# A change to a kernel

A Trainium2 kernel in raw Bass. Each change is traced through the code before it is run; then its result is given, and at the end why.

## The inputs

From the reference program:

~~~python
kernel_name = 'mk_vit_tower_d1_tok_img512_r4_0f24f9'
~~~

The reference program's inputs, by name, type and shape:

~~~text
x: float32 [64, 3, 196, 196]
L0_tok_W: float32 [128, 588]
L0_tok_b: float32 [128]
L0_tok_token: float32 [1, 128]
L0_tok_pos: float32 [197, 128]
L0_attn_Wk: float32 [128, 128]
L0_attn_bk: float32 [128]
L0_attn_Wv: float32 [128, 128]
L0_attn_bv: float32 [128]
L0_attn_Wq: float32 [128, 128]
L0_attn_bq: float32 [128]
L0_attn_Wo: float32 [128, 128]
L0_attn_bo: float32 [128]
L0_ffn_r_w1: float32 [128, 32]
L0_ffn_r_b1: float32 [32]
L0_ffn_r_w2: float32 [32, 3]
L0_ffn_r_b2: float32 [3]
L0_ffn_wq0: float32 [128, 128]
L0_ffn_wk0: float32 [128, 128]
L0_ffn_wv0: float32 [128, 128]
L0_ffn_wo0: float32 [128, 128]
L0_ffn_wq1: float32 [128, 128]
L0_ffn_wk1: float32 [128, 64]
L0_ffn_wv1: float32 [128, 64]
L0_ffn_wo1: float32 [128, 128]
L0_ffn_wq2: float32 [128, 128]
L0_ffn_wk2: float32 [128, 16]
L0_ffn_wv2: float32 [128, 16]
L0_ffn_wo2: float32 [128, 128]
~~~

## The kernel

This version passes the check below. Parts that the changes do not touch are left out, as marked.

~~~python
from contextlib import ExitStack
import concourse.bass as bass
from concourse import mybir
B, C, H, P, D = 64, 3, 196, 14, 128
N = H // P
S = N * N + 1
T = (S + 1) // 2
SP = 2 * T
IN = C * P * P
HEADS, DK = 8, 16
KV = (8, 4, 1)
ROWS = C * P
SHIFTS = 3
STEPS = (P + SHIFTS - 1) // SHIFTS
KROWS = SHIFTS * ROWS
WIDE = (N - 1) * P + STEPS
LR, DECAY, EPS = 0.1, 0.9, 1e-05
RING = 4
SPLIT = 4
BIAS_ROW = 96
CHUNK = 2 * SP
F32 = mybir.dt.float32
F32R = mybir.dt.float32r
I32 = mybir.dt.int32
ALU = mybir.AluOpType
ACT = mybir.ActivationFunctionType
AX = mybir.AxisListType
class Image:
    def __init__(self, round_, ring):
        self.round, self.ring = round_, ring
    @property
    def i(self):
        return self.round * RING + self.ring
    def back(self, lag):
        return Image(self.round + (self.ring - lag) // RING, (self.ring - lag) % RING)
    def exists(self):
        return not isinstance(self.round, int) or 0 <= self.i < B
    def has(self, earlier):
        return not isinstance(self.round, int) or self.i >= earlier
def run_slots(engine, slot, lag):
    for n in range(2 * RING):
        slot(Image(n // RING, n % RING))
    with engine.Fori(2, B // RING) as turn:
        for u in range(RING):
            slot(Image(turn, u))
    for n in range(B, B + lag):
        slot(Image(n // RING, n % RING))
def two(ap):
    return ap.rearrange("p (t e) -> p t e", t=2)
def prepare(nc, keep, ins):
    with ExitStack() as ctx:
        sb = lambda name, shape, dt=F32: ctx.enter_context(nc.sbuf_tensor(name, shape, dt))
        sem = lambda name: ctx.enter_context(nc.semaphore(name))
# ... lines 54 to 62 left out
        ps = ctx.enter_context(nc.psum_tensor("prep_ps", [128, 8, 512], F32))
# ... lines 64 to 83 left out
        block = ctx.enter_context(nc.Block())
        @block.sync
        def _(sp):
            for to, of in loads:
                sp.dma_start(to, of).then_inc(loaded, 16)
            sp.wait_ge(loaded, 16 * len(loads))
        @block.gpsimd
        def _(pool):
            ident = keep["ident"]
            nc.gpsimd.memset(ident[:, :], 0.0).then_inc(pool_step, 1)
            nc.gpsimd.iota(steps_i[:, :], pattern=[[1, SP]], base=-1, channel_multiplier=-1).then_inc(pool_step, 1)
            nc.gpsimd.memset(base_t[:, :], DECAY).then_inc(pool_step, 1)
            nc.gpsimd.memset(keep["half"][:, :], -0.5).then_inc(pool_step, 1)
            pool.wait_ge(pool_step, 4)
            nc.gpsimd.affine_select(out=ident[:, :], in_=ident[:, :], compare_op=ALU.not_equal, fill=1.0, base=0,
                                    pattern=[[-1, 128]], channel_multiplier=1).then_inc(pool_step, 1)
            nc.gpsimd.tensor_copy(steps_f[:, :], steps_i[:, :]).then_inc(pool_step, 1)
            pool.wait_ge(pool_step, 6)
            nc.gpsimd.tensor_tensor(power[:, :], base_t[:, :], steps_f[:, :], ALU.pow).then_inc(pool_step, 1)
            pool.wait_ge(pool_step, 7)
            nc.gpsimd.tensor_scalar(power[:, :], power[:, :], LR, None, ALU.mult).then_inc(pool_step, 1)
            pool.wait_ge(pool_step, 8)
            nc.gpsimd.affine_select(out=keep["mask"][:, 0:SP], in_=power[:, :], compare_op=ALU.is_ge, fill=0.0,
                                    base=-1, pattern=[[1, SP]], channel_multiplier=-1).then_inc(pool_step, 1)
            pool.wait_ge(pool_step, 9)
            nc.gpsimd.tensor_copy(keep["mask"][:, SP:SP + T], keep["mask"][:, 0:T]).then_inc(pool_step, 1)
        @block.vector
        def _(dve):
            nc.vector.memset(w_perm[:, :, :], 0.0).then_inc(dve_step, 1)
            dve.wait_ge(dve_step, 1)
            dve.wait_ge(loaded, 16 * len(loads))
            for g in range(SHIFTS):
                for s in range(STEPS):
                    if g * STEPS + s < P:
                        src = w_rows[:, :].rearrange("h (r j) -> h r j", j=P)[:, :, g * STEPS + s]
                        last = nc.vector.tensor_copy(w_perm[:, s, g * ROWS:(g + 1) * ROWS], src)
            last.then_inc(dve_step, 1)
            nc.vector.tensor_copy(bv_wide[:, :], bv_col[:, :].to_broadcast([D, T])).then_inc(dve_step, 1)
            for i, n in enumerate(KV):
                rep = HEADS // n
                sets = keep["sets"][:, i * 4 * D:(i + 1) * 4 * D].rearrange("p (w e) -> p w e", w=4)
                nc.vector.tensor_copy(sets[:, 0, :].rearrange("p (d h) -> p d h", d=DK),
                                      raw[i][0][:, :].rearrange("p (h d) -> p d h", d=DK))
                for g in range(rep):
                    nc.vector.tensor_copy(
                        sets[:, 1, :].rearrange("p (d r g) -> p d r g", d=DK, g=rep)[:, :, :, g],
                        raw[i][1][:, :].rearrange("p (r d) -> p d r", d=DK))
                    nc.vector.tensor_copy(
                        sets[:, 2, :].rearrange("p (r g d) -> p r g d", d=DK, g=rep)[:, :, g, :],
                        raw[i][2][:, :].rearrange("p (r d) -> p r d", d=DK))
                last = nc.vector.tensor_copy(sets[:, 3, :], raw[i][3][:, :])
            last.then_inc(dve_step, 1)
            dve.wait_ge(pe_step, 1)
            nc.vector.tensor_scalar(keep["add_t"][:, 1:S], ps[:, 6, 1:S], b_col[:, :], None, ALU.add)
            nc.vector.tensor_tensor(keep["add_t"][:, 0:1], ps[:, 6, 0:1], token_col[:, :], ALU.add).then_inc(dve_step, 1)
        @block.tensor
        def _(pe):
            pe.wait_ge(pool_step, 10)
            pe.wait_ge(dve_step, 3)
            pe.wait_ge(loaded, 16 * len(loads))
            ident = keep["ident"]
            nc.tensor.transpose(ps[:, 6, 0:T], pos_rows[:, 0, :], ident[0:T, 0:T])
            nc.tensor.transpose(ps[:, 6, T:S], pos_rows[0:S - T, 1, :], ident[0:S - T, 0:S - T]).then_inc(pe_step, 1)
            nc.tensor.transpose(ps[:, 5, 0:D], wv[:, :], ident[:, :]).then_inc(pe_step, 1)
            for s in range(STEPS):
                last = nc.tensor.transpose(ps[:, s, 0:D], w_perm[:, s, :], ident[:, :])
            last.then_inc(pe_step, 1)
            pe.wait_ge(act_step, 1)
            nc.tensor.matmul(ps[:, 7, 0:D], wv_t[:, :], wo[:, :], start=True, stop=True).then_inc(pe_step, 1)
            pe.wait_ge(act_step, 3)
            nc.tensor.matmul(ps[0:T, 7, 0:D], bv_wide[:, :], wo[:, :], start=True, stop=True).then_inc(pe_step, 1)
        @block.scalar
        def _(act):
            act.wait_ge(pe_step, 2)
            nc.scalar.activation(wv_t[:, :], ps[:, 5, 0:D], ACT.Copy).then_inc(act_step, 1)
            act.wait_ge(pe_step, 3)
            nc.scalar.activation(keep["w_tok"][:, :, :], ps[:, 0:STEPS, 0:D], ACT.Copy).then_inc(act_step, 1)
            act.wait_ge(pe_step, 4)
            nc.scalar.activation(keep["wvo"][:, :], ps[:, 7, 0:D], ACT.Copy).then_inc(act_step, 1)
            act.wait_ge(pe_step, 5)
            nc.scalar.activation(keep["bvo"][:, 0, :], ps[0:T, 7, 0:D], ACT.Copy)
            nc.scalar.activation(keep["bvo"][:, 1, :], ps[0:T, 7, 0:D], ACT.Copy).then_inc(act_step, 1)
def first(nc, keep, image):
    with ExitStack() as ctx:
        sb = lambda name, shape, dt=F32: ctx.enter_context(nc.sbuf_tensor(name, shape, dt))
        sem = lambda name: ctx.enter_context(nc.semaphore(name))
        ident, add_t, x2t, h1, sums = (keep[k] for k in ("ident", "add_t", "x2t", "h1", "sums"))
# ... lines 171 to 181 left out
        ps = ctx.enter_context(nc.psum_tensor("ps", [128, 8, 512], F32))
        TOK, ROW, XT1, QK, VV, SC, OUT, XT2 = range(8)
# ... lines 184 to 188 left out
        qk_done, v_done, qk_ready, v_ready = (sem(x) for x in ("qk_done", "v_done", "qk_ready", "v_ready"))
# ... lines 190 to 192 left out
        IMG_DMAS = 16 * SHIFTS * C
        LAG = 6
        block = ctx.enter_context(nc.Block())
        def h1_of(b):
            return two(h1[:, bass.ds(b.i * 2 * D, 2 * D)])
        @block.sync
        def _(sp):
            sp.wait_ge(set_up, 1)
            def slot(b):
                if not b.exists():
                    return
                if b.has(RING):
                    sp.wait_ge(patches_done, b.i - RING + 1)
                for g in range(SHIFTS):
                    for c in range(C):
                        x0 = g * STEPS
                        cols = min(WIDE, H - x0)
                        src = image[bass.ds(b.i, 1), c, :, x0:x0 + cols].rearrange("a (i p) w -> (a p) i w", p=P)
                        r0 = g * ROWS + c * P
                        sp.dma_start(img[b.ring][r0:r0 + P, :, 0:cols], src).then_inc(img_in[b.ring], 16)
            run_slots(sp, slot, 0)
# ... lines 214 to 366 left out
        @block.gpsimd
        def _(pool):
            def slot(n):
                b = n.back(5)
                if b.exists():
                    pool.wait_ge(var2_done, b.i + 1)
                    nc.gpsimd.tensor_tensor(rstd2[:, :], var2[:, :], keep["half"][:, :], ALU.pow).then_inc(rstd2_done, 1)
                b = n.back(1)
                if b.exists():
                    pool.wait_ge(var1_done, b.i + 1)
                    nc.gpsimd.tensor_tensor(rstd1[:, :], var1[:, :], keep["half"][:, :], ALU.pow).then_inc(rstd1_done, 1)
            run_slots(pool, slot, LAG)
        @block.scalar
        def _(act):
            act.wait_ge(set_up, 1)
            def slot(n):
                b = n.back(6)
                if b.exists():
                    act.wait_ge(turned2, b.i + 1)
                    nc.scalar.activation(x2t[:, bass.ds(b.i * SP, S)], ps[:, XT2, 0:S], ACT.Copy,
                                         accum_out=sums[:, bass.ds(b.i, 1)]).then_inc(x2t_ready, 1)
                b = n.back(3)
                if b.exists():
                    act.wait_ge(qk_done, b.i + 1)
                    if b.has(1):
                        act.wait_ge(scores_done, b.i)
                    nc.scalar.activation(qkt[:, 0, :], ps[:, QK, 0:SP], ACT.Identity, bias=keep["bq"][:, :])
                    nc.scalar.activation(qkt[:, 1, :], ps[:, QK, SP:2 * SP], ACT.Identity,
                                         bias=keep["bk"][:, :]).then_inc(qk_ready, 1)
                b = n.back(2)
                if b.exists():
                    act.wait_ge(turned1, b.i + 1)
                    if b.has(1):
                        act.wait_ge(v_done, b.i)
                    nc.scalar.activation(x1t[:, 0:S], ps[:, XT1, 0:S], ACT.Copy).then_inc(x1t_ready, 1)
            run_slots(act, slot, LAG)
def route(nc, keep):
    with ExitStack() as ctx:
        sb = lambda name, shape, dt=F32: ctx.enter_context(nc.sbuf_tensor(name, shape, dt))
        sem = lambda name: ctx.enter_context(nc.semaphore(name))
        HID, K = D // 4, len(KV)
        mean = sb("mean", [D, B])
        hidden = sb("hidden", [HID, B])
        logits, e, prob = sb("logits", [B, K]), sb("e", [B, K]), sb("prob_r", [B, K])
        nmax, total, rtotal = sb("nmax", [B, 1]), sb("total", [B, 1]), sb("rtotal", [B, 1])
        best12, not0, is2 = sb("best12", [B, 1]), sb("not0", [B, 1]), sb("is2", [B, 1])
        choice = sb("choice_col", [B, 128])
        ps = ctx.enter_context(nc.psum_tensor("route_ps", [128, 3, 512], F32))
        v, p, a = sem("route_v"), sem("route_p"), sem("route_a")
        block = ctx.enter_context(nc.Block())
        @block.vector
        def _(dve):
            nc.vector.memset(choice[:, :], 0.0)
            nc.vector.tensor_scalar(mean[:, :], keep["sums"][:, :], 1.0 / S, None, ALU.mult).then_inc(v, 1)
            dve.wait_ge(p, 1)
            nc.vector.tensor_scalar(hidden[:, :], ps[0:HID, 0, 0:B], keep["r_b1"][:, :], 0.0,
                                    ALU.add, ALU.max).then_inc(v, 1)
            dve.wait_ge(p, 2)
            nc.vector.tensor_tensor(logits[:, :], ps[0:B, 1, 0:K], keep["r_b2"][:, :], ALU.add).then_inc(v, 1)
            dve.wait_ge(v, 3)
            nc.vector.tensor_reduce(nmax[:, :], logits[:, :], AX.X, ALU.max, negate=True).then_inc(v, 1)
            dve.wait_ge(a, 1)
            nc.vector.reciprocal(rtotal[:, :], total[:, :]).then_inc(v, 1)
            dve.wait_ge(v, 5)
            nc.vector.tensor_scalar(prob[:, :], e[:, :], rtotal[:, :], None, ALU.mult).then_inc(v, 1)
            dve.wait_ge(v, 6)
            nc.vector.tensor_tensor(best12[:, :], prob[:, 1:2], prob[:, 2:3], ALU.max)
            nc.vector.tensor_tensor(is2[:, :], prob[:, 2:3], prob[:, 1:2], ALU.is_gt).then_inc(v, 1)
            dve.wait_ge(v, 7)
            nc.vector.tensor_tensor(not0[:, :], prob[:, 0:1], best12[:, :], ALU.is_lt).then_inc(v, 1)
            dve.wait_ge(v, 8)
            nc.vector.tensor_scalar(choice[:, 0:1], is2[:, :], 1.0, not0[:, :], ALU.add, ALU.mult).then_inc(v, 1)
            dve.wait_ge(p, 3)
            nc.vector.tensor_copy(keep["choice"][:, :], ps[0:1, 2, 0:B]).then_inc(v, 1)
        @block.scalar
        def _(act):
            act.wait_ge(v, 4)
            nc.scalar.activation(e[:, :], logits[:, :], ACT.Exp, bias=nmax[:, :], accum_out=total[:, :]).then_inc(a, 1)
        @block.tensor
        def _(pe):
            pe.wait_ge(v, 1)
            nc.tensor.matmul(ps[0:HID, 0, 0:B], keep["r_w1"][:, :], mean[:, :], start=True, stop=True).then_inc(p, 1)
            pe.wait_ge(v, 2)
            nc.tensor.matmul(ps[0:B, 1, 0:K], hidden[:, :], keep["r_w2"][:, :], start=True, stop=True).then_inc(p, 1)
            pe.wait_ge(v, 9)
            nc.tensor.transpose(ps[:, 2, 0:B], choice[:, :], keep["ident"][0:B, 0:B]).then_inc(p, 1)
def second(nc, keep, out):
    with ExitStack() as ctx:
        sb = lambda name, shape, dt=F32: ctx.enter_context(nc.sbuf_tensor(name, shape, dt))
        sem = lambda name: ctx.enter_context(nc.semaphore(name))
        ident, x2t, h1 = (keep[k] for k in ("ident", "x2t", "h1"))
        x_in = [sb(f"x_in{j}", [D, SP]) for j in range(RING)]
        w_in = [sb(f"w_in{j}", [D, 4, D]) for j in range(RING)]
        q_stack = [sb(f"q_stack{j}", [BIAS_ROW + 2, HEADS, SP], F32R) for j in range(RING)]
        k_stack = [sb(f"k_stack{j}", [BIAS_ROW + 2, HEADS, SP], F32R) for j in range(RING)]
        qk_hi = [sb(f"qk_hi{j}", [D, 2 * SP], F32R) for j in range(2)]
        qk_lo = [sb(f"qk_lo{j}", [D, 2 * SP], F32R) for j in range(2)]
        v_ones = [sb(f"v_ones{j}", [T, 2, HEADS, 2 * DK]) for j in range(2)]
        top = sb("top", [T, 2, HEADS])
        top_halves = sb("top_halves", [T, 2, 128])
        top_rows = [sb(f"top_rows{j}", [2 * HEADS, SP], F32R) for j in range(2)]
        prob = sb("prob", [T, 4, CHUNK])
# ... lines 469 to 473 left out
        ps = ctx.enter_context(nc.psum_tensor("ps2", [128, 8, 512], F32))
        QK, VT, M0, E0, MIX, FIN = 0, 1, 2, 4, 6, 7
        set_up = sem("set_up2")
        x_loaded = [sem(f"x_loaded{j}") for j in range(RING)]
        w_loaded = [sem(f"w_loaded{j}") for j in range(RING)]
        stacked = [sem(f"stacked{j}") for j in range(RING)]
        top_in = [sem(f"top_in{j}") for j in range(RING)]
        stored = [sem(f"stored{j}") for j in range(RING)]
        qk_done, hi_ready, lo_ready = sem("qk_done2"), sem("hi_ready"), sem("lo_ready")
        v_done, v_ready = sem("v_done2"), sem("v_ready2")
        m_done, m_read, top_done, split_hi, split_done = (sem(x) for x in ("m_done", "m_read", "top_done", "split_hi", "split_done"))
        top_turned, top_ready = sem("top_turned"), sem("top_ready")
        e_done, exp_done, pv_done = sem("e_done"), sem("exp_done"), sem("pv_done")
        mix_ready, mix_rowed, rsum_done, mixed_ready = (sem(x) for x in ("mix_ready", "mix_rowed", "rsum_done", "mixed_ready"))
        mixed_turned, mixed_t_ready, fin_done, h2_ready = (sem(x) for x in ("mixed_turned", "mixed_t_ready", "fin_done", "h2_ready"))
        STACK_DMAS = 16 * 2 * SPLIT
        LAG = 3
        block = ctx.enter_context(nc.Block())
        def keys(kt):
            return T if kt == 0 else S - T
        @block.sync
        def _(sp):
            sp.wait_ge(set_up, 1)
            def fetch(b):
                choice = sp.value_load(keep["choice"][0:1, bass.ds(b.i, 1)], min_val=0, max_val=len(KV) - 1)
                first_column = sp.snap(choice * 4 * D)
                if b.has(RING):
                    sp.wait_ge(v_done, b.i - RING + 1)
                sp.dma_start(x_in[b.ring][:, :], x2t[:, bass.ds(b.i * SP, SP)]).then_inc(x_loaded[b.ring], 16)
                if b.has(RING):
                    sp.wait_ge(fin_done, b.i - RING + 1)
                sp.dma_start(w_in[b.ring][:, :, :].rearrange("p w e -> p (w e)"),
                             keep["sets"][:, bass.ds(first_column, 4 * D)]).then_inc(w_loaded[b.ring], 16)
            def slot(n):
                b = n
                if b.exists():
                    fetch(b)
                    sp.wait_ge(hi_ready, b.i + 1)
                    hi, lo = qk_hi[b.ring % 2], qk_lo[b.ring % 2]
                    for half, qs, ks in ((hi, (0, 1), (0, 2)), (lo, (2, 3), (1, 3))):
                        if half is lo:
                            sp.wait_ge(lo_ready, b.i + 1)
                        for to, at, groups in ((q_stack, 0, qs), (k_stack, SP, ks)):
                            for s in groups:
                                sp.dma_start(to[b.ring][s * DK:(s + 1) * DK, :, :].bitcast(F32),
                                             half[:, at:at + SP].bitcast(F32)).then_inc(stacked[b.ring], 16)
                b = n.back(1)
                if b.exists():
                    sp.wait_ge(top_ready, b.i + 1)
                    sp.dma_start(q_stack[b.ring][BIAS_ROW:BIAS_ROW + 2, :, :].bitcast(F32),
                                 top_rows[b.ring % 2][:, :].bitcast(F32)).then_inc(top_in[b.ring], 16)
                b = n.back(3)
                if b.exists():
                    sp.wait_ge(h2_ready, b.i + 1)
                    for t in range(2):
                        sp.dma_start(out[bass.ds(b.i, 1), t * T:t * T + keys(t), :].rearrange("a s e -> (a s) e"),
                                     h2[b.ring % 2][0:keys(t), t, :]).then_inc(stored[b.ring], 16)
            run_slots(sp, slot, LAG)
            for j in range(RING):
                sp.wait_ge(stored[j], 32 * B // RING)
        @block.tensor
        def _(pe):
            pe.wait_ge(set_up, 1)
            def project_qk(b):
                pe.wait_ge(x_loaded[b.ring], 16 * (b.round + 1))
                pe.wait_ge(w_loaded[b.ring], 16 * (b.round + 1))
                if b.has(1):
                    pe.wait_ge(lo_ready, b.i)
                nc.tensor.matmul(ps[:, QK, 0:SP], w_in[b.ring][:, 0, :], x_in[b.ring][:, :], start=True, stop=True)
                nc.tensor.matmul(ps[:, QK, SP:2 * SP], w_in[b.ring][:, 1, :], x_in[b.ring][:, :],
                                 start=True, stop=True).then_inc(qk_done, 1)
            def project_v(b):
                if b.has(1):
                    pe.wait_ge(top_ready, b.i)
                for t in range(2):
                    last = nc.tensor.matmul(ps[0:T, VT, t * D:(t + 1) * D], x_in[b.ring][:, t * T:(t + 1) * T],
                                            w_in[b.ring][:, 2, :], start=True, stop=True)
                last.then_inc(v_done, 1)
            def max_scores(b, c):
                if c == 0:
                    pe.wait_ge(stacked[b.ring], STACK_DMAS * (b.round + 1))
                if b.has(1) or c >= 2:
                    pe.wait_ge(m_read, 8 * b.i + c - 1)
                qt = c // 4
                for j in range(2):
                    h = 2 * (c % 4) + j
                    last = nc.tensor.matmul(ps[0:T, M0 + c % 2, j * SP:(j + 1) * SP],
                                            q_stack[b.ring][0:BIAS_ROW, h, qt * T:(qt + 1) * T],
                                            k_stack[b.ring][0:BIAS_ROW, h, :], start=True, stop=True)
                last.then_inc(m_done, 1)
            def key_scores(b, c):
                if c == 0:
                    pe.wait_ge(top_in[b.ring], 16 * (b.round + 1))
                if b.has(1) or c >= 2:
                    pe.wait_ge(exp_done, 8 * b.i + c - 1)
                kt = (c // 2) % 2
                for j in range(2):
                    h = 4 * (c // 4) + 2 * (c % 2) + j
                    last = nc.tensor.matmul(ps[0:T, E0 + c % 2, j * SP:(j + 1) * SP],
                                            k_stack[b.ring][:, h, kt * T:(kt + 1) * T],
                                            q_stack[b.ring][:, h, :], start=True, stop=True)
                last.then_inc(e_done, 1)
            def mix_values(b, g, kt):
                if g == 0 and kt == 0:
                    pe.wait_ge(v_ready, b.i + 1)
                    if b.has(1):
                        pe.wait_ge(mix_ready, b.i)
                pe.wait_ge(exp_done, 8 * b.i + 4 * g + 2 * kt + 2)
                for j in range(4):
                    c = 4 * g + 2 * kt + j // 2
                    last = nc.tensor.matmul(ps[32 * j:32 * j + 32, MIX, g * SP:(g + 1) * SP],
                                            v_ones[b.ring % 2][0:keys(kt), kt, 4 * g + j, :],
                                            prob[0:keys(kt), c % 4, (j % 2) * SP:(j % 2 + 1) * SP],
                                            start=(kt == 0), stop=(kt == 1))
                last.then_inc(pv_done, 1)
            def turn_top(b):
                pe.wait_ge(split_done, b.i + 1)
                pe.wait_ge(v_ready, b.i + 1)
                for t in range(2):
                    last = nc.tensor.transpose(ps[:, VT, t * T:(t + 1) * T], top_halves[:, t, :], ident[0:T, 0:T])
                last.then_inc(top_turned, 1)
            def row_mix(b):
                pe.wait_ge(mix_ready, b.i + 1)
                if b.has(1):
# ... lines 598 to 602 left out
                last.then_inc(mix_rowed, 1)
            def turn_mixed(b):
                pe.wait_ge(mixed_ready, b.i + 1)
                for t in range(2):
                    last = nc.tensor.transpose(ps[:, FIN, t * T:(t + 1) * T], mixed[:, t, :], ident[0:T, 0:T])
                last.then_inc(mixed_turned, 1)
            def project_out(b):
                pe.wait_ge(mixed_t_ready, b.i + 1)
                for t in range(2):
                    last = nc.tensor.matmul(ps[0:T, FIN, t * D:(t + 1) * D], mixed_t[:, t * T:(t + 1) * T],
                                            w_in[b.ring][:, 3, :], start=True, stop=True)
                last.then_inc(fin_done, 1)
            def slot(n):
                now, maxed, mixing, ending = n, n.back(1), n.back(2), n.back(3)
                plan = [
                    (project_qk, now), (max_scores, maxed, 0), (max_scores, maxed, 1),
                    (key_scores, mixing, 0), (key_scores, mixing, 1), (max_scores, maxed, 2),
                    (row_mix, ending), (max_scores, maxed, 3), (key_scores, mixing, 2), (key_scores, mixing, 3),
                    (max_scores, maxed, 4), (mix_values, mixing, 0, 0), (max_scores, maxed, 5),
                    (key_scores, mixing, 4), (key_scores, mixing, 5), (max_scores, maxed, 6),
                    (mix_values, mixing, 0, 1), (max_scores, maxed, 7), (turn_mixed, ending),
                    (key_scores, mixing, 6), (key_scores, mixing, 7), (turn_top, maxed),
                    (mix_values, mixing, 1, 0), (project_v, now), (project_out, ending), (mix_values, mixing, 1, 1),
                ]
                for step, b, *which in plan:
                    if b.exists():
                        step(b, *which)
            run_slots(pe, slot, LAG)
        @block.vector
        def _(dve):
            nc.vector.memset(top_halves[:, :, :], 0.0)
            for j in range(2):
                nc.vector.memset(v_ones[j][:, :, :, DK:], 1.0)
            for j in range(RING):
                nc.vector.memset(q_stack[j][SPLIT * DK:BIAS_ROW, :, :].bitcast(F32), 0.0)
                nc.vector.memset(k_stack[j][SPLIT * DK:BIAS_ROW, :, :].bitcast(F32), 0.0)
                last = nc.vector.memset(k_stack[j][BIAS_ROW:, :, :].bitcast(F32), 1.0)
            last.then_inc(set_up, 1)
            def low_halves(b):
                dve.wait_ge(hi_ready, b.i + 1)
                if b.has(2):
                    e = b.back(2)
                    dve.wait_ge(stacked[e.ring], STACK_DMAS * (e.round + 1))
                nc.vector.tensor_tensor(qk_lo[b.ring % 2][:, :], ps[:, QK, 0:2 * SP],
                                        qk_hi[b.ring % 2][:, :].bitcast(F32), ALU.subtract).then_inc(lo_ready, 1)
            def maximum(b, c):
                dve.wait_ge(m_done, 8 * b.i + c + 1)
                cols = ps[0:T, M0 + c % 2, 0:CHUNK].rearrange("p (h s) -> p h s", h=2)[:, :, 0:S]
                nc.vector.tensor_reduce(top[:, c // 4, 2 * (c % 4):2 * (c % 4) + 2], cols, AX.X, ALU.max,
                                        negate=True).then_inc(m_read, 1)
            def split_top(b):
                dve.wait_ge(m_read, 8 * b.i + 8)
                if b.has(1):
                    dve.wait_ge(top_turned, b.i)
                nc.vector.tensor_copy(top_halves[:, :, 0:HEADS].bitcast(F32R), top[:, :, :]).then_inc(split_hi, 1)
                dve.wait_ge(split_hi, b.i + 1)
                nc.vector.tensor_tensor(top_halves[:, :, HEADS:2 * HEADS], top[:, :, :], top_halves[:, :, 0:HEADS],
                                        ALU.subtract).then_inc(split_done, 1)
            def normalise(b):
                dve.wait_ge(mix_rowed, b.i + 1)
                view = ps[0:T, FIN, :].rearrange("p (x c) -> p x c", c=2 * DK)
                nc.vector.reciprocal(rsum[:, :], view[:, :, DK]).then_inc(rsum_done, 1)
                dve.wait_ge(rsum_done, b.i + 1)
                if b.has(1):
                    dve.wait_ge(mixed_turned, b.i)
                nc.vector.tensor_tensor(mixed[:, :, :].rearrange("p t (x c) -> p (t x) c", c=DK), view[:, :, 0:DK],
                                        rsum[:, :].unsqueeze(2).to_broadcast([T, 16, DK]),
                                        ALU.mult).then_inc(mixed_ready, 1)
            def finish(b):
                dve.wait_ge(fin_done, b.i + 1)
                if b.has(2):
                    e = b.back(2)
                    dve.wait_ge(stored[e.ring], 32 * (e.round + 1))
                nc.vector.tensor_tensor(h2[b.ring % 2][:, :, :], two(ps[0:T, FIN, 0:2 * D]),
                                        two(h1[:, bass.ds(b.i * 2 * D, 2 * D)]), ALU.add).then_inc(h2_ready, 1)
            def slot(n):
                now, maxed, ending = n, n.back(1), n.back(3)
                plan = [(maximum, maxed, 0), (low_halves, now), (maximum, maxed, 1), (maximum, maxed, 2),
                        (normalise, ending)]
                plan += [(maximum, maxed, c) for c in range(3, 8)]
                plan += [(split_top, maxed), (finish, ending)]
                for step, b, *which in plan:
                    if b.exists():
                        step(b, *which)
            run_slots(dve, slot, LAG)
        @block.scalar
        def _(act):
            act.wait_ge(set_up, 1)
            def high_halves(b):
                act.wait_ge(qk_done, b.i + 1)
                if b.has(2):
                    e = b.back(2)
                    act.wait_ge(stacked[e.ring], STACK_DMAS * (e.round + 1))
                nc.scalar.activation(qk_hi[b.ring % 2][:, :], ps[:, QK, 0:2 * SP], ACT.Copy).then_inc(hi_ready, 1)
            def exponent(b, c):
                act.wait_ge(e_done, 8 * b.i + c + 1)
                if b.has(1) or c >= 4:
                    act.wait_ge(pv_done, 4 * b.i + c // 2 - 1)
                nc.scalar.activation(prob[:, c % 4, :], ps[0:T, E0 + c % 2, 0:CHUNK], ACT.Exp,
                                     scale=DK ** -0.5).then_inc(exp_done, 1)
            def keep_mix(b):
                act.wait_ge(pv_done, 4 * (b.i + 1))
                if b.has(1):
                    act.wait_ge(mix_rowed, b.i)
                nc.scalar.activation(mix[:, :, :].rearrange("p g s -> p (g s)"), ps[:, MIX, 0:2 * SP],
                                     ACT.Copy).then_inc(mix_ready, 1)
            def keep_mixed_t(b):
                act.wait_ge(mixed_turned, b.i + 1)
                if b.has(1):
                    act.wait_ge(fin_done, b.i)
                nc.scalar.activation(mixed_t[:, :], ps[:, FIN, 0:SP], ACT.Copy).then_inc(mixed_t_ready, 1)
            def top_row(b):
                act.wait_ge(top_turned, b.i + 1)
                if b.has(2):
                    e = b.back(2)
                    act.wait_ge(top_in[e.ring], 16 * (e.round + 1))
                nc.scalar.activation(top_rows[b.ring % 2][:, :], ps[0:2 * HEADS, VT, 0:SP], ACT.Copy).then_inc(top_ready, 1)
            def keep_v(b):
                act.wait_ge(v_done, b.i + 1)
                if b.has(2):
                    act.wait_ge(pv_done, 4 * (b.i - 1))
                nc.scalar.activation(v_ones[b.ring % 2][:, :, :, 0:DK],
                                     ps[0:T, VT, 0:2 * D].rearrange("p (t h d) -> p t h d", t=2, d=DK),
                                     ACT.Copy).then_inc(v_ready, 1)
            def slot(n):
                now, maxed, mixing, ending = n, n.back(1), n.back(2), n.back(3)
                plan = [(keep_mix, ending), (high_halves, now)]
                plan += [(exponent, mixing, c) for c in range(6)]
                plan += [(keep_mixed_t, ending), (exponent, mixing, 6), (exponent, mixing, 7),
                         (top_row, maxed), (keep_v, now)]
                for step, b, *which in plan:
                    if b.exists():
                        step(b, *which)
            run_slots(act, slot, LAG)
def build(nc, ins, out):
    with ExitStack() as whole:
        sb = lambda name, shape, dt=F32: whole.enter_context(nc.sbuf_tensor(name, shape, dt))
        keep = {
            "ident": sb("ident", [128, 128]),
            "r_w1": sb("r_w1", [D, D // 4]), "r_b1": sb("r_b1", [D // 4, 1]),
            "r_w2": sb("r_w2", [D // 4, len(KV)]), "r_b2": sb("r_b2", [B, len(KV)]),
            "sets": sb("sets", [D, len(KV) * 4 * D]),
            "x2t": sb("x2t", [D, B * SP]), "h1": sb("h1", [T, B * 2 * D]),
            "sums": sb("sums", [D, B]), "choice": sb("choice", [1, B], I32),
        }
        with ExitStack() as part:
            sb = lambda name, shape: part.enter_context(nc.sbuf_tensor(name, shape, F32))
# ... lines 750 to 755 left out
            }
            prepare(nc, keep, ins)
            first(nc, keep, ins["x"])
        route(nc, keep)
        second(nc, keep, out)
INPUTS = ["x", "L0_tok_W", "L0_tok_b", "L0_tok_token", "L0_tok_pos",
          "L0_attn_Wk", "L0_attn_bk", "L0_attn_Wv", "L0_attn_bv", "L0_attn_Wq", "L0_attn_bq", "L0_attn_Wo", "L0_attn_bo",
# ... lines 763 to 766 left out
def kernel(**inputs):
# ... lines 768 to 772 left out
    for name in INPUTS:
        a = np.ascontiguousarray(inputs[name])
        arrays[f"in_{name}"] = a
        ins[name] = nc.dram_tensor(f"in_{name}", a.shape, mybir.dt.from_np(a.dtype), kind="ExternalInput").ap()
    out = nc.dram_tensor("out", (B, S, D), F32, kind="ExternalOutput").ap()
# ... lines 778 to 780 left out
~~~

## The check

Each version is built for the chip and then run in the instruction-level simulator with its race detector on. The run must end, and the outputs must be finite and agree with the reference within bounds. A version can fail by a data race, a semaphore race, a deadlock, NaN or inf, wrong values, a read of memory that it has not written, or a refusal by the build. The simulator fills memory that was never written with NaN and refuses most reads of bytes that still belong to an earlier tile.

## Change 1, to the kernel above

~~~diff
--- before.py
+++ after.py
@@ -17,7 +17,7 @@
 LR, DECAY, EPS = 0.1, 0.9, 1e-05
 RING = 4
 SPLIT = 4
-BIAS_ROW = 96
+BIAS_ROW = SPLIT * DK + 2
 CHUNK = 2 * SP
 F32 = mybir.dt.float32
 F32R = mybir.dt.float32r
@@ -438,6 +438,11 @@
             nc.vector.tensor_scalar(choice[:, 0:1], is2[:, :], 1.0, not0[:, :], ALU.add, ALU.mult).then_inc(v, 1)
             dve.wait_ge(p, 3)
             nc.vector.tensor_copy(keep["choice"][:, :], ps[0:1, 2, 0:B]).then_inc(v, 1)
+        @block.gpsimd
+        def _(pool):
+            for j in range(RING):
+                nc.gpsimd.memset(keep["stack"][j][SPLIT * DK:, :, 0, :].bitcast(F32), 0.0)
+                nc.gpsimd.memset(keep["stack"][j][SPLIT * DK:, :, 1, :].bitcast(F32), 1.0)
         @block.scalar
         def _(act):
             act.wait_ge(v, 4)
@@ -454,13 +459,11 @@
     with ExitStack() as ctx:
         sb = lambda name, shape, dt=F32: ctx.enter_context(nc.sbuf_tensor(name, shape, dt))
         sem = lambda name: ctx.enter_context(nc.semaphore(name))
-        ident, x2t, h1 = (keep[k] for k in ("ident", "x2t", "h1"))
+        ident, x2t, h1, stack = (keep[k] for k in ("ident", "x2t", "h1", "stack"))
         x_in = [sb(f"x_in{j}", [D, SP]) for j in range(RING)]
-        w_in = [sb(f"w_in{j}", [D, 4, D]) for j in range(RING)]
-        q_stack = [sb(f"q_stack{j}", [BIAS_ROW + 2, HEADS, SP], F32R) for j in range(RING)]
-        k_stack = [sb(f"k_stack{j}", [BIAS_ROW + 2, HEADS, SP], F32R) for j in range(RING)]
-        qk_hi = [sb(f"qk_hi{j}", [D, 2 * SP], F32R) for j in range(2)]
-        qk_lo = [sb(f"qk_lo{j}", [D, 2 * SP], F32R) for j in range(2)]
+        w_in = [sb(f"w_in{j}", [D, 3, D]) for j in range(RING)]
+        wo_in = [sb(f"wo_in{j}", [D, D]) for j in range(2)]
+        qk = [sb(f"qk{j}", [D, 4, SP], F32R) for j in range(2)]
         v_ones = [sb(f"v_ones{j}", [T, 2, HEADS, 2 * DK]) for j in range(2)]
         top = sb("top", [T, 2, HEADS])
         top_halves = sb("top_halves", [T, 2, 128])
@@ -474,77 +477,85 @@
         ps = ctx.enter_context(nc.psum_tensor("ps2", [128, 8, 512], F32))
         QK, VT, M0, E0, MIX, FIN = 0, 1, 2, 4, 6, 7
         set_up = sem("set_up2")
-        x_loaded = [sem(f"x_loaded{j}") for j in range(RING)]
-        w_loaded = [sem(f"w_loaded{j}") for j in range(RING)]
+        x_copied, w_copied, wo_copied = sem("x_copied"), sem("w_copied"), sem("wo_copied")
         stacked = [sem(f"stacked{j}") for j in range(RING)]
         top_in = [sem(f"top_in{j}") for j in range(RING)]
         stored = [sem(f"stored{j}") for j in range(RING)]
         qk_done, hi_ready, lo_ready = sem("qk_done2"), sem("hi_ready"), sem("lo_ready")
         v_done, v_ready = sem("v_done2"), sem("v_ready2")
-        m_done, m_read, top_done, split_hi, split_done = (sem(x) for x in ("m_done", "m_read", "top_done", "split_hi", "split_done"))
+        m_done, m_read, split_hi, split_done = (sem(x) for x in ("m_done", "m_read", "split_hi", "split_done"))
         top_turned, top_ready = sem("top_turned"), sem("top_ready")
         e_done, exp_done, pv_done = sem("e_done"), sem("exp_done"), sem("pv_done")
         mix_ready, mix_rowed, rsum_done, mixed_ready = (sem(x) for x in ("mix_ready", "mix_rowed", "rsum_done", "mixed_ready"))
         mixed_turned, mixed_t_ready, fin_done, h2_ready = (sem(x) for x in ("mixed_turned", "mixed_t_ready", "fin_done", "h2_ready"))
-        STACK_DMAS = 16 * 2 * SPLIT
-        LAG = 3
+        STACK_DMAS = 16 * SPLIT
+        LAG = 4
         block = ctx.enter_context(nc.Block())
         def keys(kt):
             return T if kt == 0 else S - T
+        @block.gpsimd
+        def _(pool):
+            def weights_of(b):
+                choice = pool.value_load(keep["choice"][0:1, bass.ds(b.i, 1)], min_val=0, max_val=len(KV) - 1)
+                return pool.snap(choice * 4 * D)
+            def copy_in(b):
+                first_column = weights_of(b)
+                if b.has(RING):
+                    pool.wait_ge(v_done, b.i - RING + 1)
+                nc.gpsimd.tensor_copy(w_in[b.ring][:, :, :].rearrange("p w e -> p (w e)"),
+                                      keep["sets"][:, bass.ds(first_column, 3 * D)]).then_inc(w_copied, 1)
+                nc.gpsimd.tensor_copy(x_in[b.ring][:, :], x2t[:, bass.ds(b.i * SP, SP)]).then_inc(x_copied, 1)
+            def copy_wo(b):
+                first_column = weights_of(b)
+                if b.has(2):
+                    pool.wait_ge(fin_done, b.i - 1)
+                nc.gpsimd.tensor_copy(wo_in[b.ring % 2][:, :],
+                                      keep["sets"][:, bass.ds(first_column + 3 * D, D)]).then_inc(wo_copied, 1)
+            def slot(n):
+                if n.exists():
+                    copy_in(n)
+                b = n.back(3)
+                if b.exists():
+                    copy_wo(b)
+            run_slots(pool, slot, 3)
         @block.sync
         def _(sp):
             sp.wait_ge(set_up, 1)
-            def fetch(b):
-                choice = sp.value_load(keep["choice"][0:1, bass.ds(b.i, 1)], min_val=0, max_val=len(KV) - 1)
-                first_column = sp.snap(choice * 4 * D)
-                if b.has(RING):
-                    sp.wait_ge(v_done, b.i - RING + 1)
-                sp.dma_start(x_in[b.ring][:, :], x2t[:, bass.ds(b.i * SP, SP)]).then_inc(x_loaded[b.ring], 16)
-                if b.has(RING):
-                    sp.wait_ge(fin_done, b.i - RING + 1)
-                sp.dma_start(w_in[b.ring][:, :, :].rearrange("p w e -> p (w e)"),
-                             keep["sets"][:, bass.ds(first_column, 4 * D)]).then_inc(w_loaded[b.ring], 16)
             def slot(n):
                 b = n
                 if b.exists():
-                    fetch(b)
-                    sp.wait_ge(hi_ready, b.i + 1)
-                    hi, lo = qk_hi[b.ring % 2], qk_lo[b.ring % 2]
-                    for half, qs, ks in ((hi, (0, 1), (0, 2)), (lo, (2, 3), (1, 3))):
-                        if half is lo:
-                            sp.wait_ge(lo_ready, b.i + 1)
-                        for to, at, groups in ((q_stack, 0, qs), (k_stack, SP, ks)):
-                            for s in groups:
-                                sp.dma_start(to[b.ring][s * DK:(s + 1) * DK, :, :].bitcast(F32),
-                                             half[:, at:at + SP].bitcast(F32)).then_inc(stacked[b.ring], 16)
-                b = n.back(1)
+                    sp.wait_ge(lo_ready, b.i + 1)
+                    for s, (q_half, k_half) in enumerate(((0, 2), (0, 3), (1, 2), (1, 3))):
+                        sp.dma_start(stack[b.ring][s:SPLIT * DK:SPLIT, :, :, :].bitcast(F32),
+                                     qk[b.ring % 2][:, q_half:k_half + 1:k_half - q_half, :].bitcast(F32)
+                                     ).then_inc(stacked[b.ring], 16)
+                b = n.back(2)
                 if b.exists():
                     sp.wait_ge(top_ready, b.i + 1)
-                    sp.dma_start(q_stack[b.ring][BIAS_ROW:BIAS_ROW + 2, :, :].bitcast(F32),
+                    sp.dma_start(stack[b.ring][BIAS_ROW:BIAS_ROW + 2, :, 0, :].bitcast(F32),
                                  top_rows[b.ring % 2][:, :].bitcast(F32)).then_inc(top_in[b.ring], 16)
-                b = n.back(3)
+                b = n.back(5)
                 if b.exists():
                     sp.wait_ge(h2_ready, b.i + 1)
                     for t in range(2):
                         sp.dma_start(out[bass.ds(b.i, 1), t * T:t * T + keys(t), :].rearrange("a s e -> (a s) e"),
                                      h2[b.ring % 2][0:keys(t), t, :]).then_inc(stored[b.ring], 16)
-            run_slots(sp, slot, LAG)
+            run_slots(sp, slot, LAG + 1)
             for j in range(RING):
                 sp.wait_ge(stored[j], 32 * B // RING)
         @block.tensor
         def _(pe):
             pe.wait_ge(set_up, 1)
             def project_qk(b):
-                pe.wait_ge(x_loaded[b.ring], 16 * (b.round + 1))
-                pe.wait_ge(w_loaded[b.ring], 16 * (b.round + 1))
+                pe.wait_ge(x_copied, b.i + 1)
+                pe.wait_ge(w_copied, b.i + 1)
                 if b.has(1):
                     pe.wait_ge(lo_ready, b.i)
                 nc.tensor.matmul(ps[:, QK, 0:SP], w_in[b.ring][:, 0, :], x_in[b.ring][:, :], start=True, stop=True)
                 nc.tensor.matmul(ps[:, QK, SP:2 * SP], w_in[b.ring][:, 1, :], x_in[b.ring][:, :],
                                  start=True, stop=True).then_inc(qk_done, 1)
             def project_v(b):
-                if b.has(1):
-                    pe.wait_ge(top_ready, b.i)
+                pe.wait_ge(top_ready, b.i + 1)
                 for t in range(2):
                     last = nc.tensor.matmul(ps[0:T, VT, t * D:(t + 1) * D], x_in[b.ring][:, t * T:(t + 1) * T],
                                             w_in[b.ring][:, 2, :], start=True, stop=True)
@@ -558,8 +569,8 @@
                 for j in range(2):
                     h = 2 * (c % 4) + j
                     last = nc.tensor.matmul(ps[0:T, M0 + c % 2, j * SP:(j + 1) * SP],
-                                            q_stack[b.ring][0:BIAS_ROW, h, qt * T:(qt + 1) * T],
-                                            k_stack[b.ring][0:BIAS_ROW, h, :], start=True, stop=True)
+                                            stack[b.ring][0:BIAS_ROW, h, 0, qt * T:(qt + 1) * T],
+                                            stack[b.ring][0:BIAS_ROW, h, 1, :], start=True, stop=True)
                 last.then_inc(m_done, 1)
             def key_scores(b, c):
                 if c == 0:
@@ -570,25 +581,27 @@
                 for j in range(2):
                     h = 4 * (c // 4) + 2 * (c % 2) + j
                     last = nc.tensor.matmul(ps[0:T, E0 + c % 2, j * SP:(j + 1) * SP],
-                                            k_stack[b.ring][:, h, kt * T:(kt + 1) * T],
-                                            q_stack[b.ring][:, h, :], start=True, stop=True)
+                                            stack[b.ring][:, h, 1, kt * T:(kt + 1) * T],
+                                            stack[b.ring][:, h, 0, :], start=True, stop=True)
                 last.then_inc(e_done, 1)
-            def mix_values(b, g, kt):
-                if g == 0 and kt == 0:
+            def mix_values(b, g):
+                if g == 0:
                     pe.wait_ge(v_ready, b.i + 1)
                     if b.has(1):
                         pe.wait_ge(mix_ready, b.i)
-                pe.wait_ge(exp_done, 8 * b.i + 4 * g + 2 * kt + 2)
-                for j in range(4):
-                    c = 4 * g + 2 * kt + j // 2
-                    last = nc.tensor.matmul(ps[32 * j:32 * j + 32, MIX, g * SP:(g + 1) * SP],
-                                            v_ones[b.ring % 2][0:keys(kt), kt, 4 * g + j, :],
-                                            prob[0:keys(kt), c % 4, (j % 2) * SP:(j % 2 + 1) * SP],
-                                            start=(kt == 0), stop=(kt == 1))
+                pe.wait_ge(exp_done, 8 * b.i + 4 * g + 4)
+                for kt in range(2):
+                    for j in range(4):
+                        c = 2 * kt + j // 2
+                        last = nc.tensor.matmul(ps[32 * j:32 * j + 32, MIX, g * SP:(g + 1) * SP],
+                                                v_ones[b.ring % 2][0:keys(kt), kt, 4 * g + j, :],
+                                                prob[0:keys(kt), c, (j % 2) * SP:(j % 2 + 1) * SP],
+                                                start=(kt == 0), stop=(kt == 1))
                 last.then_inc(pv_done, 1)
             def turn_top(b):
                 pe.wait_ge(split_done, b.i + 1)
-                pe.wait_ge(v_ready, b.i + 1)
+                if b.has(1):
+                    pe.wait_ge(v_ready, b.i)
                 for t in range(2):
                     last = nc.tensor.transpose(ps[:, VT, t * T:(t + 1) * T], top_halves[:, t, :], ident[0:T, 0:T])
                 last.then_inc(top_turned, 1)
@@ -608,21 +621,21 @@
                 last.then_inc(mixed_turned, 1)
             def project_out(b):
                 pe.wait_ge(mixed_t_ready, b.i + 1)
+                pe.wait_ge(wo_copied, b.i + 1)
                 for t in range(2):
                     last = nc.tensor.matmul(ps[0:T, FIN, t * D:(t + 1) * D], mixed_t[:, t * T:(t + 1) * T],
-                                            w_in[b.ring][:, 3, :], start=True, stop=True)
+                                            wo_in[b.ring % 2][:, :], start=True, stop=True)
                 last.then_inc(fin_done, 1)
             def slot(n):
-                now, maxed, mixing, ending = n, n.back(1), n.back(2), n.back(3)
+                now, maxed, topped, mixing, ending = n, n.back(1), n.back(2), n.back(3), n.back(4)
                 plan = [
-                    (project_qk, now), (max_scores, maxed, 0), (max_scores, maxed, 1),
-                    (key_scores, mixing, 0), (key_scores, mixing, 1), (max_scores, maxed, 2),
-                    (row_mix, ending), (max_scores, maxed, 3), (key_scores, mixing, 2), (key_scores, mixing, 3),
-                    (max_scores, maxed, 4), (mix_values, mixing, 0, 0), (max_scores, maxed, 5),
-                    (key_scores, mixing, 4), (key_scores, mixing, 5), (max_scores, maxed, 6),
-                    (mix_values, mixing, 0, 1), (max_scores, maxed, 7), (turn_mixed, ending),
-                    (key_scores, mixing, 6), (key_scores, mixing, 7), (turn_top, maxed),
-                    (mix_values, mixing, 1, 0), (project_v, now), (project_out, ending), (mix_values, mixing, 1, 1),
+                    (project_qk, now), (mix_values, ending, 1), (max_scores, maxed, 0), (key_scores, mixing, 0),
+                    (max_scores, maxed, 1), (key_scores, mixing, 1), (turn_top, topped), (max_scores, maxed, 2),
+                    (row_mix, ending), (key_scores, mixing, 2), (max_scores, maxed, 3), (key_scores, mixing, 3),
+                    (project_v, topped), (max_scores, maxed, 4), (key_scores, mixing, 4),
+                    (max_scores, maxed, 5), (mix_values, mixing, 0), (turn_mixed, ending), (key_scores, mixing, 5),
+                    (max_scores, maxed, 6), (key_scores, mixing, 6), (project_out, ending),
+                    (max_scores, maxed, 7), (key_scores, mixing, 7),
                 ]
                 for step, b, *which in plan:
                     if b.exists():
@@ -632,21 +645,16 @@
         def _(dve):
             nc.vector.memset(top_halves[:, :, :], 0.0)
             for j in range(2):
-                nc.vector.memset(v_ones[j][:, :, :, DK:], 1.0)
-            for j in range(RING):
-                nc.vector.memset(q_stack[j][SPLIT * DK:BIAS_ROW, :, :].bitcast(F32), 0.0)
-                nc.vector.memset(k_stack[j][SPLIT * DK:BIAS_ROW, :, :].bitcast(F32), 0.0)
-                last = nc.vector.memset(k_stack[j][BIAS_ROW:, :, :].bitcast(F32), 1.0)
+                last = nc.vector.memset(v_ones[j][:, :, :, DK:], 1.0)
             last.then_inc(set_up, 1)
             def low_halves(b):
                 dve.wait_ge(hi_ready, b.i + 1)
-                if b.has(2):
-                    e = b.back(2)
-                    dve.wait_ge(stacked[e.ring], STACK_DMAS * (e.round + 1))
-                nc.vector.tensor_tensor(qk_lo[b.ring % 2][:, :], ps[:, QK, 0:2 * SP],
-                                        qk_hi[b.ring % 2][:, :].bitcast(F32), ALU.subtract).then_inc(lo_ready, 1)
+                nc.vector.tensor_tensor(qk[b.ring % 2][:, 1::2, :], two(ps[:, QK, 0:2 * SP]),
+                                        qk[b.ring % 2][:, 0::2, :].bitcast(F32), ALU.subtract).then_inc(lo_ready, 1)
             def maximum(b, c):
                 dve.wait_ge(m_done, 8 * b.i + c + 1)
+                if c == 0 and b.has(1):
+                    dve.wait_ge(split_done, b.i)
                 cols = ps[0:T, M0 + c % 2, 0:CHUNK].rearrange("p (h s) -> p h s", h=2)[:, :, 0:S]
                 nc.vector.tensor_reduce(top[:, c // 4, 2 * (c % 4):2 * (c % 4) + 2], cols, AX.X, ALU.max,
                                         negate=True).then_inc(m_read, 1)
@@ -676,11 +684,10 @@
                 nc.vector.tensor_tensor(h2[b.ring % 2][:, :, :], two(ps[0:T, FIN, 0:2 * D]),
                                         two(h1[:, bass.ds(b.i * 2 * D, 2 * D)]), ALU.add).then_inc(h2_ready, 1)
             def slot(n):
-                now, maxed, ending = n, n.back(1), n.back(3)
+                now, maxed, ending = n, n.back(1), n.back(4)
                 plan = [(maximum, maxed, 0), (low_halves, now), (maximum, maxed, 1), (maximum, maxed, 2),
-                        (normalise, ending)]
-                plan += [(maximum, maxed, c) for c in range(3, 8)]
-                plan += [(split_top, maxed), (finish, ending)]
+                        (maximum, maxed, 3), (normalise, ending), (maximum, maxed, 4), (maximum, maxed, 5),
+                        (maximum, maxed, 6), (maximum, maxed, 7), (split_top, maxed), (finish, ending)]
                 for step, b, *which in plan:
                     if b.exists():
                         step(b, *which)
@@ -693,15 +700,17 @@
                 if b.has(2):
                     e = b.back(2)
                     act.wait_ge(stacked[e.ring], STACK_DMAS * (e.round + 1))
-                nc.scalar.activation(qk_hi[b.ring % 2][:, :], ps[:, QK, 0:2 * SP], ACT.Copy).then_inc(hi_ready, 1)
+                nc.scalar.activation(qk[b.ring % 2][:, 0::2, :], two(ps[:, QK, 0:2 * SP]), ACT.Copy).then_inc(hi_ready, 1)
             def exponent(b, c):
                 act.wait_ge(e_done, 8 * b.i + c + 1)
-                if b.has(1) or c >= 4:
-                    act.wait_ge(pv_done, 4 * b.i + c // 2 - 1)
+                if c >= 4:
+                    act.wait_ge(pv_done, 2 * b.i + 1)
+                elif b.has(1):
+                    act.wait_ge(pv_done, 2 * b.i)
                 nc.scalar.activation(prob[:, c % 4, :], ps[0:T, E0 + c % 2, 0:CHUNK], ACT.Exp,
                                      scale=DK ** -0.5).then_inc(exp_done, 1)
             def keep_mix(b):
-                act.wait_ge(pv_done, 4 * (b.i + 1))
+                act.wait_ge(pv_done, 2 * (b.i + 1))
                 if b.has(1):
                     act.wait_ge(mix_rowed, b.i)
                 nc.scalar.activation(mix[:, :, :].rearrange("p g s -> p (g s)"), ps[:, MIX, 0:2 * SP],
@@ -720,16 +729,16 @@
             def keep_v(b):
                 act.wait_ge(v_done, b.i + 1)
                 if b.has(2):
-                    act.wait_ge(pv_done, 4 * (b.i - 1))
+                    act.wait_ge(pv_done, 2 * (b.i - 1))
                 nc.scalar.activation(v_ones[b.ring % 2][:, :, :, 0:DK],
                                      ps[0:T, VT, 0:2 * D].rearrange("p (t h d) -> p t h d", t=2, d=DK),
                                      ACT.Copy).then_inc(v_ready, 1)
             def slot(n):
-                now, maxed, mixing, ending = n, n.back(1), n.back(2), n.back(3)
-                plan = [(keep_mix, ending), (high_halves, now)]
-                plan += [(exponent, mixing, c) for c in range(6)]
-                plan += [(keep_mixed_t, ending), (exponent, mixing, 6), (exponent, mixing, 7),
-                         (top_row, maxed), (keep_v, now)]
+                now, topped, mixing, ending = n, n.back(2), n.back(3), n.back(4)
+                plan = [(high_halves, now), (keep_mix, ending), (exponent, mixing, 0), (exponent, mixing, 1),
+                        (top_row, topped), (exponent, mixing, 2), (exponent, mixing, 3), (keep_v, topped),
+                        (exponent, mixing, 4), (keep_mixed_t, ending), (exponent, mixing, 5),
+                        (exponent, mixing, 6), (exponent, mixing, 7)]
                 for step, b, *which in plan:
                     if b.exists():
                         step(b, *which)
@@ -756,6 +765,8 @@
             }
             prepare(nc, keep, ins)
             first(nc, keep, ins["x"])
+        keep["stack"] = [whole.enter_context(nc.sbuf_tensor(f"stack{j}", [BIAS_ROW + 2, HEADS, 2, SP], F32R))
+                         for j in range(RING)]
         route(nc, keep)
         second(nc, keep, out)
 INPUTS = ["x", "L0_tok_W", "L0_tok_b", "L0_tok_token", "L0_tok_pos",
~~~

### Trace

1. Hunks, in order.
 - `BIAS_ROW` becomes 66.
 - `route` gains Pool memsets on `keep["stack"]`.
 - `second`: one `stack` of [68, 8, 2, 198] per ring slot replaces `q_stack`/`k_stack`; `qk` replaces `qk_hi`/`qk_lo`; `w_in` keeps 3 matrices; `wo_in` is new.
 - Semaphores `x_copied`, `w_copied`, `wo_copied` replace `x_loaded`/`w_loaded`; `STACK_DMAS` is 64, `LAG` 4.
 - Pool block: `copy_in`, `copy_wo`. SP: four stack DMAs, top rows at lag 2, stores at lag 5.
 - PE: the VT order is swapped, `mix_values` merged, the plan reordered. DVE drops stack memsets and a `stacked` wait, adds a `split_done` wait.
 - ACT: output views, `pv_done` counts and plan.
 - `build` allocates `stack` before `route`.

2. Space. S=197, T=99, SP=198. Four stacks take 4·12672 = 50688 bytes per partition, equal to the old eight of 6336. `qk` is 2·3168, as before. `w_in` plus `wo_in` is 6144+1024 against 8192. Growth is negative in `second`. The stacks come after `part` closes, so `first` gains nothing.

3. Who writes stack rows 64..67 before the first read? `memset(keep["stack"][j][SPLIT * DK:, :, 0, :]...0.0)` and slot 1 with 1.0, both starting at partition 64. `max_scores` reads rows 0:66, so rows 64,65 contribute 0·1 = 0. `key_scores` reads all 68; rows 66,67 of slot 0 come from the `top_in` DMA. Every row has a writer and finite contents.

4. Does anything order those memsets, and the `choice` write, before `second`? The memsets carry no increment, and Pool's `value_load` has no wait on `set_up`. In the unchanged code `route`'s DVE reads `keep["sums"]`, written by ACT in `first`, with no wait at all, and each phase takes fresh PSUM over the earlier one. The phase boundary must therefore order engines. SP's DMA into row 66 and PE's reads also lie past that boundary. This rests on the Block boundary.

5. Stack layout. ACT writes `qk[...][:, 0::2, :]` from `two(ps[:, QK, ...])`: slot 0 is q high, slot 2 k high. DVE writes 1::2: q low, k low. The slices `q_half:k_half+1:k_half-q_half` give (0,2), (0,3), (1,2), (1,3): all four products. Destination `stack[s:64:4]` flattens as (d, h, t, e), 16·8·2·198. The source flattens as (p=d·8+h, t, e), the same order. Row 4d+s holds q and k of one d and one pairing, so the contraction is a permutation of the old one. Four DMAs give 64, matching `STACK_DMAS = 16 * SPLIT`.

6. Is the DMA legal? The partition step of 4 sits in dim 0 on the destination; the source keeps 128 partitions in dim 0. The Trainium skill's DMA page warns about later dims stepping partitions; as written, neither side does. Whether the builder can match a four-dimensional split to a [128, 2, 198] source is unseen, so a small doubt remains. The old copy had the same kind of shape mismatch with one dim fewer.

7. `low_halves` lost its `stacked` wait. ACT's `high_halves(b)` waits `stacked` for image b-2 and then increments `hi_ready`; DVE waits `hi_ready, b.i + 1`. The order passes through. SP waits only `lo_ready`, which follows `hi_ready`, so both halves are written. Closed.

8. Stack reuse: image 4 overwrites ring 0 of image 0. `key_scores(0)` ends in PE slot 3; `project_qk(4)` opens slot 4. SP waits `lo_ready` 5, behind `qk_done` 5. The Trainium skill's TensorE page has matmuls completing in program order, so image 0's reads are over. For image 40, `key_scores(36)` is in slot 39, again earlier. Top rows come later still.

9. Pool copies. `copy_in(4)` waits `v_done` 1: `project_v(0)`, the last reader of `x_in[0]` and `w_in[0]`, is done, and `project_qk(0)` came earlier. `project_out` now reads `wo_in`. `copy_wo(2)` waits `fin_done` 1, so `project_out(0)` is done; `project_out(b)` waits `wo_copied, b.i + 1`. Columns: first_column+384, width 128, the fourth matrix. Pool sees only SBUF. The last trip, `copy_wo(63)`, is slot 66, covered by lag 3.

10. VT. `turn_top(b)` waits `v_ready` b, ACT `top_row` reads, `project_v(b)` waits `top_ready` b+1, `keep_v` reads. At b=0 the first wait is skipped; the bank is unused. One writer or reader at a time.

11. Mixing. Chunk c = 4g+2kt+j//2 lands in `prob[c % 4]`; the new index 2kt+j//2 agrees. `pv_done` counts 2 per image: `exponent` c≥4 waits 2b+1, which is group 0 of b; c<4 waits 2b, group 1 of b-1. `keep_mix` waits 2(b+1). `keep_v(b)` waits 2(b-1), both groups of b-2, the previous holder of `v_ones[b % 2]`. Group 1's `start` clears bits over the bank and quadrant, but group 0 is already finished and the data stays.

12. `top`: `maximum(b,0)` waits `split_done` b, image b-1. `split_top(b)` waits `top_turned` b; `turn_top(b-1)` is in PE slot b+1 and needs only `split_done` from DVE slot b. No cycle.

13. Could the new plans deadlock? Take steady slot n. PE's `mix_values(n-4,1)` needs exponents from ACT slot n-1, all present. ACT's `keep_mix` needs that. `exponent 2` stands after `top_row(n-2)`, which needs `turn_top`, issued before `key_scores 2`. `key_scores 4` needs `exponent 2`: reached. `keep_v` needs `project_v(n-2)`, issued before `key_scores 4`. `exponent 4` needs `mix_values(n-3,0)`, which needs `exponent 3` and `v_ready` of slot n-1: reached. `keep_mixed_t` needs `turn_mixed`, which needs `normalise`, after `maximum 3` and `row_mix`, both earlier. `exponent 5` follows, `key_scores 7` needs it, `project_out` stands before. `max_scores 6` needs `maximum 4`, behind `normalise`. No cycle; `row_mix` is partly unseen.

14. SP. In slot n it waits `lo_ready` n+1, `top_ready` of n-2, `h2_ready` of n-5. `key_scores(n-3)` needs `top_in` from SP slot n-1, whose waits are on slot n-1 or earlier work. `finish(b)` wants `stored` of b-2, issued in SP slot b+3. The last store, image 63, is in slot 68, covered by LAG+1 = 5. At turn 2, `back(5)` gives image 3, so the symbolic `exists` is true.

15. Forecast. The riskiest new access is the interleaved stack DMA; step 5 settles its values, and `sp.wait_ge(lo_ready, b.i + 1)` with PE's in-order slots closes its ordering. Remaining doubts are a build limit on that DMA and the unseen lines of `row_mix`. A pass is most likely.

Verdict before the run: it passes the check (chance of passing: 80 in 100).

### Result

The version passed the check. It also gave the right result on a Trainium2 chip.

## Why change 1 passed

A near version failed with a data race:

~~~text
RaceCondition: Single-core race (core 0)
WRITE(top) without proper synchronization with prior op READ(top) which is DVE instruction #1297, but this WRITE is only synchronized with DVE instructions through #1296.
Prior Instruction I-3945 : DVE TensorTensor wait:S[split_hi]>=1 out=[dt.float32@top_halves_set+8:[[256, 99], [128, 2], [1, 8]]] in=[dt.float32@top_set:[[16, 99], [1, 16]], dt.float32@top_halves_set:[[256, 99], [128, 2], [1, 8]]] op=AluOpType.subtract  update:S[split_done]++1
[cut]
~~~

From that version to this one:

~~~diff
--- before.py
+++ after.py
@@ -654,4 +654,6 @@
             def maximum(b, c):
                 dve.wait_ge(m_done, 8 * b.i + c + 1)
+                if c == 0 and b.has(1):
+                    dve.wait_ge(split_done, b.i)
                 cols = ps[0:T, M0 + c % 2, 0:CHUNK].rearrange("p (h s) -> p h s", h=2)[:, :, 0:S]
                 nc.vector.tensor_reduce(top[:, c // 4, 2 * (c % 4):2 * (c % 4) + 2], cols, AX.X, ALU.max,
~~~

The easiest place to break is `top`, the single unbuffered tile that `maximum` writes and `split_top` reads, both on DVE. The checker's message gives the rule: a later DVE write must be synchronised with an earlier DVE read; being next in the same queue did not satisfy it.

In the kernel before the change that ordering came round through PE. `(turn_top, maxed)` waited `split_done, b.i + 1` and stood in the slot before `max_scores` of the next image, so the `m_done` that `maximum` waits on already implied the split was over.

The change moves the turn to `(turn_top, topped)`. For image b-1 it now runs in PE slot b+1, after `(max_scores, maxed, 0)` of image b. So `m_done` 8b+1 no longer implies `split_done` b.

The added `if c == 0 and b.has(1): dve.wait_ge(split_done, b.i)` restores the order directly. `split_done` reaches b only after `split_top(b-1)` has done both reads, since its subtract follows `dve.wait_ge(split_hi, b.i + 1)`. The maxima c = 1 to 7 are issued behind that wait.

The near version lacks just these two lines. Its message names the subtract with `split_hi>=1`, which is image 0, as the unsynchronised read; the writer is likely `maximum` of image 1, chunk 0. The near version on a chip: not run.

The trace in hindsight. Step 12 holds the deciding fact: "`maximum(b,0)` waits `split_done` b, image b-1", and it places `turn_top(b-1)` in PE slot b+1 correctly. It does not say that moving `turn_top` later removed the old protection through `m_done`, and step 15 ranks the stack DMA as riskiest, whereas the near version broke at `top`.



The result settles the doubt in step 6: the build accepts the [128, 2, 198] source against the split destination, and the values are right. Step 4 rested on the Block boundary ordering the engines between phases, and step 13 left `row_mix` partly unseen; the pass shows no race or deadlock at either. The run on the chip gave the right result as well.

To carry over. When a pipeline reorder moves a consumer such as `turn_top` behind the next image's producer, check every single-buffered tile whose reuse was ordered only through that consumer's wait, here `top`, even where reader and writer share one engine.
